# A change to a kernel

A Trainium2 kernel in raw Bass. Each change is traced through the code before it is run; then its result is given, and at the end why.

## The inputs

From the reference program:

~~~python
kernel_name = 'mk_recurrent_d2_jaxref_r4_91b905'
~~~

The reference program's inputs, by name, type and shape:

~~~text
L0_attn_x: float32 [4, 2048, 256]
L0_attn_w_qkv: float32 [768, 256]
L0_attn_w_out: float32 [256, 256]
L0_attn_b_out: float32 [256]
L0_ffn_gate_w: float32 [16, 256]
L0_ffn_We1: float32 [16, 127, 256]
L0_ffn_be1: float32 [16, 127]
L0_ffn_We3: float32 [16, 127, 256]
L0_ffn_be3: float32 [16, 127]
L0_ffn_We2: float32 [16, 255, 128]
L0_ffn_be2: float32 [16, 255]
L0_ffn_Ws1: float32 [255, 256]
L0_ffn_bs1: float32 [255]
L0_ffn_Ws3: float32 [255, 256]
L0_ffn_bs3: float32 [255]
L0_ffn_Ws2: float32 [255, 256]
L0_ffn_bs2: float32 [255]
L1_attn_W_q: float32 [256, 256]
L1_attn_W_k: float32 [256, 256]
L1_attn_W_v: float32 [256, 256]
L1_attn_W_o: float32 [256, 256]
L1_attn_gn_weight: float32 [256]
L1_attn_gn_bias: float32 [256]
L1_ffn_w_gate: float32 [704, 256]
L1_ffn_w_up: float32 [704, 256]
L1_ffn_w_down: float32 [256, 704]
~~~

## The kernel

This version passes the check below. Parts that the changes do not touch are left out, as marked.

~~~python
from contextlib import ExitStack
import math
import numpy as np
import concourse.bass as bass
from concourse import mybir
ALU = mybir.AluOpType
ACT = mybir.ActivationFunctionType
AX = mybir.AxisListType.X
F32, F16, BF16, I32 = mybir.dt.float32, mybir.dt.float16, mybir.dt.bfloat16, mybir.dt.int32
P = 128
D = 256
C = D // P
BATCH, SEQ = 4, 2048
TOK = BATCH * SEQ
TILES = TOK // P
TB = SEQ // P
G = 4
GROUPS = TILES // G
H, DH = 16, 16
E, TOPK = 16, 2
INTER = 127
# ... lines 22 to 34 left out
Y_SCALE, ST_SCALE = 2.0 ** -4, 2.0 ** -8
WS = 64.0
EPS_LN, EPS_T, EPS_DEN, EPS_GN = 1e-5, 1e-6, 1e-6, 1e-5
LAG = 2
EXPERT_TILES = 2
# ... lines 40 to 67 left out
    def __init__(self, n, slot, pair, slot4=None):
        self.n, self.slot, self.pair, self.slot4 = n, slot, pair, slot4
def done4(t):
    return t.n + 5
def done(t):
    return t.n + (LAG + 1)
def prev(t):
    return t.n + LAG
def free(t):
    return t.n + 1
# ... lines 78 to 112 left out
class Phase(ExitStack):
# ... lines 114 to 121 left out
    def sb(self, name, shape, dt=F32):
        return self.enter_context(self.nc.sbuf_tensor(f"{self.name}_{name}", shape, dt))
# ... lines 124 to 126 left out
    def sems(self, names):
        return [self.sem(n) for n in names.split()]
    def slot_sems(self, name):
        return [self.sem(f"{name}{u}") for u in range(LAG)]
def prime(eng, *sems):
    for s in sems:
        eng.sem_inc(s, LAG)
def through(eng, passed):
    eng.sem_inc(passed, 1)
def split3(pe, out, lhs, rhs, first, last):
    pairs = ((0, 0), (1, 0), (0, 1))
    for n, (a, b) in enumerate(pairs):
        mm = pe.matmul(out, lhs[a], rhs[b], start=first and n == 0, stop=last and n == 2,
                       skip_group_check=True)
    return mm
class SplitWeights:
    def __init__(self, ph, loads, jobs, stages=None):
# ... lines 144 to 146 left out
        self.const, self.hi, self.lo = ph.sems("wconst whi wlo")
# ... lines 148 to 154 left out
    def act_split(self, act):
        for stage, ready, (_, hi, _) in zip(self.stages, self.landed_at, self.jobs):
            act.wait_ge(ready, 16)
            act.activation(hi, stage[:], ACT.Copy, scale=WS).then_inc(self.hi, 1)
    def dve_split(self, dve):
        for n, (stage, (_, hi, lo)) in enumerate(zip(self.stages, self.jobs)):
            dve.wait_ge(self.hi, n + 1)
            dve.scalar_tensor_tensor(lo, stage[:], WS, hi, ALU.mult, ALU.subtract).then_inc(self.lo, 1)
# ... lines 163 to 170 left out
class Quant:
    MAGIC = 2.0 ** 22
    LEAST = 1.5 * 2.0 ** 22
    def __init__(self, ph, name, width, scale, work=None, rstep=None):
        self.width, self.blocks, self.scale_out = width, width // BLK, scale
        sb = lambda n, w, dt=F32: ph.sb(f"{name}_{n}", [P, LAG, w], dt)
# ... lines 177 to 186 left out
        (self.am, self.st, self.rs, self.v, self.mg, self.up, self.q, self.xq, self.hi, self.lo, self.filled) = (
            ph.sem(f"{name}_{n}") for n in "amax step rstep v magic up q xq hi lo filled".split())
# ... lines 189 to 220 left out
    def act_magic(self, act, t):
# ... lines 222 to 224 left out
        act.activation(self.big[:, u], self.work[u], ACT.Abs, scale=self.MAGIC).then_inc(self.mg, 1)
    def dve_round(self, dve, t):
        u = t.slot
        dve.wait_ge(self.mg, done(t))
        dve.scalar_tensor_tensor(self.work[u], self.big[:, u], self.LEAST, self.work[u],
                                 ALU.max, ALU.subtract).then_inc(self.up, 1)
    def dve_grid(self, dve, t):
        u = t.slot
        dve.wait_ge(self.up, done(t))
        dve.scalar_tensor_tensor(self.work[u], self.big[:, u], self.LEAST, self.work[u],
                                 ALU.max, ALU.subtract).then_inc(self.q, 1)
# ... lines 236 to 242 left out
    def act_hi(self, act, t, out):
        act.wait_ge(self.xq, done(t))
        act.activation(out, self.shaped(t, out), ACT.Copy, scale=self.scale_out).then_inc(self.hi, 1)
    def low(self, eng, t, hi, lo):
        eng.wait_ge(self.hi, done(t))
        if self.scale_out == 1:
            eng.tensor_tensor(lo, self.shaped(t, hi), hi, ALU.subtract).then_inc(self.lo, 1)
        else:
            eng.scalar_tensor_tensor(lo, self.shaped(t, hi), self.scale_out, hi, ALU.mult, ALU.subtract).then_inc(self.lo, 1)
# ... lines 252 to 262 left out
class QuantApart(QuantLeast):
# ... lines 264 to 272 left out
    def act_magic(self, act, t):
# ... lines 274 to 276 left out
        act.activation(self.big[:, u], self.work[u], ACT.Abs, scale=self.MAGIC).then_inc(self.mg, 1)
    def dve_grid(self, dve, t):
        u = t.slot
        dve.wait_ge(self.up, done(t))
        dve.scalar_tensor_tensor(self.big[:, u], self.big[:, u], self.LEAST, self.work[u],
                                 ALU.max, ALU.subtract).then_inc(self.q, 1)
# ... lines 283 to 289 left out
class WeightRounding:
# ... lines 291 to 294 left out
    def __init__(self, ph, ps, w_dram, ident, GU, DN):
# ... lines 296 to 302 left out
        self.s_turn, self.s_evac = ph.sems("wturn wevac")
        self.bank = ps[:, 7, :].bitcast(F16)
# ... lines 305 to 311 left out
        both = 2 * FF // P
# ... lines 313 to 361 left out
    def act_evacuate(self, act, n):
# ... lines 363 to 367 left out
        act.activation(dst, src, ACT.Copy).then_inc(self.s_evac, 1)
def phase_norm_ffn(nc, ps, x_dram, mhalf, xT_all, xq_T, GU, DN, W1, apart, loads, jobs):
    half, both, K, U = FF // 2, 2 * FF // P, 11, 2
    PAIRS = TILES // U
    with Phase(nc, "ffn") as ph:
# ... lines 373 to 380 left out
        th = ph.sb("th", [P, LAG, 2, half])
# ... lines 382 to 398 left out
        s_sum, s_sq, s_ve, s_rstd, s_shift, s_xn, s_hi, s_lo, s_pass = ph.sems(
            "sum sq ve rstd shift xn hi lo pass")
        s_up, s_th, s_h = ([ph.sem(f"{n}{k}") for k in range(2)] for n in ("up", "th", "h"))
        s_upc, s_down, s_g, s_const, s_whi, s_wlo, s_least, s_away = ph.sems("upc down g const whi wlo least away")
# ... lines 403 to 436 left out
        def _(pe):
# ... lines 438 to 455 left out
            def down(t):
                pe.wait_ge(s_hT[t.slot], landed(t))
                pe.wait_ge(s_g, prev(t))
                for c in range(both + FFC):
                    ins = pe.matmul(down_ps, hT[:, t.slot, c % both], DN[:, c], start=c == 0,
                                    stop=c == both + FFC - 1, skip_group_check=True)
# ... lines 462 to 464 left out
        def _(act):
            prime(act, s_sum, s_sq, s_xn, s_hi, *s_th, s_upc, s_g)
            fq.prime_act(act)
            nq.prime_act(act)
            def row_sums(p):
# ... lines 470 to 472 left out
                for k in range(U):
                    ins = act.activation(junk[:, k], xin[:, p.slot, k], ACT.Copy, accum_out=sums[:, p.slot, k:k + 1])
                ins.then_inc(s_sum, 1)
            def row_squares(p):
# ... lines 477 to 479 left out
                for k in range(U):
                    ins = act.activation(junk[:, k], xin[:, p.slot, k], ACT.Square, bias=away[:, p.slot, k:k + 1],
                                         accum_out=squares[:, p.slot, k:k + 1])
                ins.then_inc(s_sq, 1)
            def normalise(p):
# ... lines 485 to 487 left out
                for k in range(U):
                    ins = act.activation(xn[:, p.slot, k], xin[:, p.slot, k], ACT.Identity,
                                         scale=rstd[:, p.slot, k:k + 1], bias=shift[:, p.slot, k:k + 1])
                ins.then_inc(s_xn, 1)
            def upper(p):
                act.wait_ge(s_xn, done(p))
                act.wait_ge(s_turn[p.slot], slot_free(p))
                act.activation(x16[:, p.slot, :, 0:D], xn[:, p.slot], ACT.Copy).then_inc(s_hi, 1)
# ... lines 496 to 498 left out
            def sigmoid(k):
                def stage(t):
                    act.wait_ge(s_up[k], done(t))
                    act.wait_ge(s_h[k], free(t))
                    act.activation(th[:, t.slot, k], gate[k], ACT.Silu, scale=1 / WS).then_inc(s_th[k], 1)
                return stage
            def up_copy(t):
                act.wait_ge(s_up[0], done(t))
                act.activation(up0[:, t.slot], upp[0], ACT.Copy, scale=1 / WS).then_inc(s_upc, 1)
# ... lines 508 to 510 left out
            def output(t):
                act.wait_ge(s_down, done(t))
                out = as_float32(xq_T)[:, bass.ds(t.n, 1)].rearrange("p o d -> p (o d)")
                act.activation(out, down_ps, ACT.Silu, scale=1 / WS).then_inc(s_g, 1)
            def weights_hi(t):
                for n, job in enumerate(jobs):
                    if isinstance(t.n, int) and t.n == TILES - 9 + 6 * n:
                        act.wait_ge(s_stage[n], 16)
                        act.activation(job[1], stage, ACT.Copy, scale=WS).then_inc(s_whi, 1)
# ... lines 520 to 524 left out
        def _(dve):
            prime(dve, s_h[1])
# ... lines 527 to 533 left out
            def swish(t):
# ... lines 535 to 537 left out
                dve.scalar_tensor_tensor(h[:, u, half:FF], th[:, u, 1], 1 / WS, upp[1],
# ... lines 539 to 543 left out
            def weights_lo(t):
                for n, job in enumerate(jobs):
                    if isinstance(t.n, int) and t.n == TILES - 9 + 6 * n:
                        dve.wait_ge(s_whi, n + 1)
                        dve.scalar_tensor_tensor(job[2], stage, WS, job[1], ALU.mult, ALU.subtract).then_inc(s_wlo, 1)
# ... lines 549 to 564 left out
        def _(pool):
            prime(pool, s_ve, s_away, s_rstd, s_shift, s_lo, s_h[0])
            fq.prime_low(pool)
            nq.prime_low(pool)
            def mean(p):
                pool.wait_ge(s_sum, done(p))
                pool.wait_ge(s_sq, free(p))
                through(pool, s_pass)
                pool.tensor_scalar(away[:, p.slot], sums[:, p.slot], -1 / D, None, ALU.mult).then_inc(s_away, 1)
            def rsqrt(p):
                pool.wait_ge(s_sq, done(p))
                through(pool, s_pass)
# ... lines 577 to 583 left out
            def part_lo(p):
                pool.wait_ge(s_hi, done(p))
                pool.tensor_tensor(x16[:, p.slot, :, D:2 * D], xn[:, p.slot], x16[:, p.slot, :, 0:D],
                                   ALU.subtract).then_inc(s_lo, 1)
            def quantised_lo(p):
                nq.low(pool, p, q16[:, p.slot, :, 0:D], q16[:, p.slot, :, D:2 * D])
            def swish(t):
# ... lines 591 to 594 left out
                pool.tensor_tensor(h[:, u, 0:half], th[:, u, 0], up0[:, u], ALU.mult).then_inc(s_h[0], 1)
# ... lines 596 to 602 left out
def phase_front(nc, ps, x_dram, ident, mhalf, mhalf8, xT_all, x16_dram, gate, scores, loads, jobs, consts, w_lo, w_hi,
# ... lines 604 to 606 left out
    with Phase(nc, "front") as ph:
# ... lines 608 to 624 left out
        cnt, pad, pinc, offset = (ph.sb(n, [P, E]) for n in ("cnt", "pad", "pinc", "offset"))
        cmp, te = ph.sb("cmp", [P, EXPERT_TILES, E]), ph.sb("te", [P, EXPERT_TILES])
# ... lines 627 to 630 left out
        (s_fill, s_stats, s_mv, s_ve, s_rstd, s_shift, s_xn, s_hi, s_lo, s_tr, s_eva, s_evd, s_gate, s_m, s_z, s_exp,
         s_sum, s_rsum, s_sc) = ph.sems("fill stats mv ve rstd shift xn hi lo tr eva evd gate m z exp sum rsum sc")
        (s_step, s_hit, s_cnt, s_last, s_choice, s_share, s_beyond, s_zero, s_bout, s_bin, s_digits,
         s_word) = ph.sems("step hit cnt last choice share beyond zero bout bin digits word")
# ... lines 635 to 675 left out
        def _(pool):
            for dst, value in ((mhalf[:, 0:G], -0.5), (mhalf8[:], -0.5), (mhalf[:, G:2 * G], 0.5)):
                pool.memset(dst, value).then_inc(s_fill, 1)
            pool.wait_ge(s_fill, 3)
# ... lines 680 to 688 left out
            def part_lo(t):
                pool.wait_ge(s_hi, t.n + 1)
                pool.tensor_tensor(x16[:, t.n % 4, :, D:2 * D], xn[:, t.slot], x16[:, t.n % 4, :, 0:D],
                                   ALU.subtract).then_inc(s_lo, 1)
# ... lines 693 to 699 left out
            pool.tensor_tensor(m1[:], m1[:], w1[:], ALU.subtract).then_inc(s_share, 1)
            pool.tensor_tensor(m2[:], m2[:], w2[:], ALU.subtract).then_inc(s_share, 1)
# ... lines 702 to 711 left out
        def _(act):
            def evacuate(t):
                act.wait_ge(s_tr, t.n + 1)
                act.activation(half(t, 0), trans[t.n % 3][0], ACT.Copy).then_inc(s_eva, 1)
            def exponent(t):
                act.wait_ge(s_z, t.n + 1)
                if t.n >= LAG:
                    act.wait_ge(s_sc, t.n - 1)
                act.activation(pexp[:, t.slot], z[:, t.slot], ACT.Exp, scale=1 / WS).then_inc(s_exp, 1)
            def normalise(t):
# ... lines 722 to 724 left out
                for k in range(G):
                    ins = act.activation(xn[:, t.slot, k], xin[:, t.n % 4, k], ACT.Identity,
                                         scale=rstd[:, t.slot, k:k + 1], bias=shift[:, t.slot, k:k + 1])
                ins.then_inc(s_xn, 1)
            def part_hi(t):
# ... lines 730 to 733 left out
                act.activation(x16[:, t.n % 4, :, 0:D], xn[:, t.slot], ACT.Copy).then_inc(s_hi, 1)
# ... lines 735 to 739 left out
        def _(pe):
# ... lines 741 to 752 left out
            def route(t):
# ... lines 754 to 757 left out
                if t.n >= LAG:
                    pe.wait_ge(s_z, t.n - 1)
                for k in range(G):
                    for c in range(C):
                        xk = xT_all[:, t.n * G + k]
                        ins = split3(pe, logits[t.slot][:, k], (xk[:, c], xk[:, C + c]),
# ... lines 764 to 777 left out
        def _(dve):
# ... lines 779 to 802 left out
            def largest(t):
# ... lines 804 to 809 left out
                dve.tensor_tensor(z[:, u], logits[u], m[:, u].unsqueeze(2).to_broadcast([P, G, E]),
                                  ALU.subtract).then_inc(s_z, 1)
# ... lines 812 to 866 left out
            step(dve.tensor_tensor(cnt[:], ends, starts, ALU.subtract))
# ... lines 868 to 878 left out
            step(dve.tensor_reduce(te[:], cmp[:], AX, ALU.add))
            step(dve.tensor_scalar(te[:], te[:], float(E - 1), None, ALU.min))
            dve.scalar_tensor_tensor(digits[:, 0:1], te[:, 1:2], float(E), te[:, 0:1], ALU.mult, ALU.add).then_inc(s_digits, 1)
            step(dve.tensor_tensor(offset[:], pinc[:], pad[:], ALU.subtract))
            step(dve.tensor_tensor(offset[:], offset[:], starts, ALU.subtract))
            dve.wait_ge(s_cnt, 2)
            step(dve.tensor_tensor(pos[:], rank, count[:, 1:].rearrange("p (e n) -> p e n", n=TILES), ALU.add))
            step(dve.tensor_tensor(pos[:], pos[:], offset[:].unsqueeze(2).to_broadcast([P, E, TILES]), ALU.add))
            step(dve.tensor_tensor(cand[:], pos[:], hit16[:], ALU.mult))
            folded(ALU.max, cand, rest, b, every)
            step(dve.tensor_copy(pos_hi[:], b[:]))
            dve.wait_ge(s_share, 6)
            folded(ALU.add, cand, pos, a, every)
            step(dve.tensor_tensor(pos_lo[:], a[:], b[:], ALU.subtract))
            dve.wait_ge(s_word, 1)
            dve.tensor_copy(tile_expert[:], words)
def phase_dense(nc, ps, xT_all, w0, bias, ones2, half, kv_sum, pos_lo, pos_hi, x16_dram, slots_dram, z_dram, e_dram, E16, late, s_zeroed):
# ... lines 896 to 902 stand in the diff
        u1 = ph.sb("u1", [P, LAG, SINTER])
        rows = late[:, LAG * 2 * D * 2 + 4 * 2 * D:LAG * 2 * D * 2 + 4 * 2 * D + 4 * 2 * D * 2].bitcast(F32).rearrange(
            "p (u k d) -> p u k d", u=4, k=2)
        hs = [rows[:, u, 0] for u in range(4)]
        zs = [rows[:, (u + ZLAG) % 4, 1] for u in range(4)]
        hs16 = ph.sb("hs16", [P, 4, 2, D], F16)
        hT = ph.sb("hT", [P, 4, 2 * C, P], F16)
        x16 = late[:, LAG * 2 * D * 2:LAG * 2 * D * 2 + 4 * 2 * D].rearrange("p (u k) -> p u k", u=4)
        junk = late[:, 0:LAG * 2 * D * 2].bitcast(F32).rearrange("p (u k d) -> p u k d", u=LAG, k=2)
        sums2, se = ph.sb("sums2", [P, LAG, 2]), ph.sb("se", [P, LAG, 2])
# ... lines 913 to 920 stand in the diff
        s_ehi, s_elo = ph.sems("ehi elo")
        s_eload = [ph.sem(f"eload{u}") for u in range(4)]
        def quarter(k):
            return slice(k * EQ, min((k + 1) * EQ, EW))
        kvp = [ps[:, u, :] for u in range(LAG)]
        shp = [ps[:, 2 + u, :] for u in range(LAG)]
        sums = [ps[:, 4 + u, 0:C * (P + 2)].rearrange("p (c m) -> p c m", c=C) for u in range(2)]
        zp = [ps[:, 6 + u, 0:s2] for u in range(LAG)]
        block = ph.enter_context(nc.Block())
        @block.sync
        def _(sp):
# ... lines 932 to 935 left out
            def turn(t):
                sp.wait_ge(s_hlo, done(t))
                if t.n >= 4:
                    sp.wait_ge(s_z, t.n - 4 + LAG + 1)
                sp.dma_start_transpose(hT[:, t.n % 4], hs16[:, t.n % 4].rearrange("p k d -> p (k d)")
                                       ).then_inc(s_hT[t.n % 4], 16)
            def store(t):
                sp.wait_ge(s_zc, done(t))
                sp.wait_ge(s_time, t.n + ZLAG + LAG + 1)
                sp.dma_start(token_tiles(z_dram)[t.n], zs[t.n % 4]).then_inc(s_store[t.n % 4], 16)
            def expert_load(t):
                if t.n >= 4:
                    sp.wait_ge(s_elo, t.n - 3)
                at = quarter(t.n % 4)
                sp.dma_start(e_stage[:, t.n % 4, 0:at.stop - at.start], e_dram[t.n // 4][:, at]).then_inc(s_eload[t.n % 4], 16)
            unrolled(TILES, [(7, turn), (0, rows_in), (11, expert_load), (12, store)])
            for u in range(4):
                sp.wait_ge(s_store[u], 16 * (TILES // 4))
# ... lines 954 to 973 stand in the diff
                batch, first = t.n // TB, t.n % TB == 0
                if first and batch >= 2:
                    pe.wait_ge(s_kvadd, batch - 1)
                for c in range(C):
                    keys = [k16[:, t.slot, part, c * P:(c + 1) * P] for part in range(2)]
                    vals = [v16[:, t.slot, part, c, 0:P + 1] for part in range(2)]
                    for n, (x, y) in enumerate(((0, 0), (1, 0), (0, 1))):
                        ins = pe.matmul(sums[batch % 2][:, c, 0:P + 1], keys[x], vals[y], start=c == 0 and n == 0 and first,
                                        stop=n == 2, skip_group_check=True)
                ins.then_inc(s_kvs, 1)
            def down(t):
                pe.wait_ge(s_hT[t.slot4], 16 * (t.n // 4) + 16)
                pe.wait_ge(s_zc, free(t))
                pe.wait_ge(s_zsq, free(t))
                for c in range(C):
                    split3(pe, zp[t.slot], (hT[:, t.slot4, c], hT[:, t.slot4, C + c]),
                           (w0("s2", c, 0), w0("s2", c, 1)), c == 0, False)
                pe.matmul(zp[t.slot], ones2[:], bias("s2"), start=False, stop=True,
                          skip_group_check=True).then_inc(s_z, 1)
            unrolled(TILES, [(7, down), (3, kv_product), (0, project)], 4)
        @block.scalar
# ... lines 995 to 1000 stand in the diff
                act.wait_ge(s_kvs, free(t))
                act.activation(v16[:, u, 0, :, 0:P], kvp[u][:, D:2 * D].rearrange("p (c m) -> p c m", c=C),
                               ACT.Copy, scale=1 / WS).then_inc(s_vhi, 1)
                act.wait_ge(s_kp, free(t))
                act.activation(kr[:, u], kvp[u][:, 0:D], ACT.Relu, scale=-1 / WS).then_inc(s_kr, 1)
                act.wait_ge(s_sh, done(t))
# ... lines 1007 to 1017 stand in the diff
                act.activation(junk[:, t.slot, 0, 0:SINTER], hs[t.slot4][:, 1:D], ACT.Square,
                               accum_out=ss[t.slot]).then_inc(s_sq, 1)
            def hidden_hi(t):
                act.wait_ge(s_time, done(t))
                act.wait_ge(s_hT[t.slot4], 16 * (t.n // 4))
                act.activation(hs16[:, t.slot4, 0], hs[t.slot4], ACT.Copy).then_inc(s_hhi, 1)
            def z_out(t):
                act.wait_ge(s_z, done(t))
                act.wait_ge(s_store[t.slot4], 16 * (t.n // 4))
                act.activation(zs[t.slot4][:, 1:D], zp[t.slot], ACT.Copy, scale=1 / WS).then_inc(s_zc, 1)
                act.wait_ge(s_time, t.n + ZLAG + 1)
                act.wait_ge(s_zsq, free(t))
                act.activation(junk[:, t.slot, 1, 0:OUTW], zp[t.slot], ACT.Square, scale=1 / WS,
                               accum_out=ssz[t.slot]).then_inc(s_zsq, 1)
            def expert_hi(t):
                at = quarter(t.slot4)
                act.wait_ge(s_eload[t.slot4], 16 * (t.n // 4) + 16)
                part = E16[:, bass.ds(t.n // 4, 1), 0, at].rearrange("p o k -> p (o k)")
                act.activation(part, e_stage[:, t.slot4, 0:at.stop - at.start], ACT.Copy, scale=WS).then_inc(s_ehi, 1)
# ... lines 1037 to 1052 stand in the diff
                if not isinstance(t.n, int) or t.n >= 4:
                    dve.wait_ge(s_hhi, t.n - 4 + LAG + 1)
# ... lines 1055 to 1066 stand in the diff
            def add_sums(t):
                if t.n % TB == TB - 1:
                    dve.wait_ge(s_kvs, done(t))
                    dve.tensor_copy(kv_sum[:, t.n // TB, :, 0:P + 1], sums[t.n // TB % 2][:, :, 0:P + 1]).then_inc(s_kvadd, 1)
            def expert_lo(t):
                at = quarter(t.n % 4)
                dve.wait_ge(s_ehi, t.n + 1)
                hi, lo = (E16[:, t.n // 4, k, at] for k in range(2))
                dve.scalar_tensor_tensor(lo, e_stage[:, t.n % 4, 0:at.stop - at.start], WS, hi, ALU.mult,
                                         ALU.subtract).then_inc(s_elo, 1)
            unrolled(TILES, [(4, add_sums), (3, hidden_lo), (2, key_lo), (1, elementwise), (11, expert_lo)], 4)
        @block.gpsimd
        def _(pool):
            prime(pool, s_te, s_time)
            pool.memset(sums2[:], 0.0).then_inc(s_zfill, 1)
            pool.wait_ge(s_zfill, 1)
            def times(n):
                u, z = n % LAG, n - ZLAG
                pool.wait_ge(s_te, n + 1)
                if n < TILES:
                    pool.wait_ge(s_sq, n + LAG + 1)
                    if n >= 4:
                        pool.wait_ge(s_hlo, n - 4 + LAG + 1)
                if z >= 0:
                    pool.wait_ge(s_zsq, z + LAG + 1)
                    pool.wait_ge(s_store[z % 4], 16 * (z // 4))
                through(pool, s_pass)
                pool.tensor_scalar(se[:, u], sums2[:, u], 1.0, EPS_T, ALU.add, ALU.max).then_inc(s_te, 1)
                pool.wait_ge(s_te, n + LAG + 1)
                first = 0 if n < TILES else 1
                pool.tensor_tensor(rows[:, n % 4, first:2, 0], se[:, u, first:2], half[:, first:2], ALU.pow).then_inc(s_time, 1)
            def scatter(t):
                pool.wait_ge(s_x16[t.n % 4], 16 * (t.n // 4) + 16)
                through(pool, s_pass)
# ... lines 1101 to 1111 left out
def phase_experts(nc, ps, E16, B16, ones2, power, tile_expert, slots_dram, rows_dram, late, kv_sum, kvm16, blocks, heads):
# ... lines 1113 to 1115 left out
    with Phase(nc, "experts") as ph:
        gT = ph.sb("gT", [P, 3, 2 * C, 2 * U, P], F16)
        th, u1 = ph.sb("th", [P, LAG, U, INTER]), ph.sb("u1", [P, LAG, U, INTER])
# ... lines 1119 to 1127 left out
        (s_up, s_th, s_u, s_s, s_sq, s_te, s_time, s_hhi, s_hlo, s_down, s_oc, s_osq, s_teo, s_one, s_pass,
         s_step) = ph.sems("up th u s sq te time hhi hlo down oc osq teo one pass step")
# ... lines 1130 to 1135 left out
        def _(sp):
# ... lines 1137 to 1144 left out
            def turn_hidden(t):
                sp.wait_ge(s_hlo, done(t))
# ... lines 1147 to 1158 left out
        def _(pool):
            prime(pool, s_time)
            pool.wait_ge(s_one, 1)
            def times(n):
                u, o = n % LAG, n - OLAG
                if n < count:
                    pool.wait_ge(s_te, n + LAG + 1)
                    if n >= 4:
                        pool.wait_ge(s_hlo, n - 4 + LAG + 1)
# ... lines 1168 to 1170 left out
                through(pool, s_pass)
# ... lines 1172 to 1176 left out
        def _(pe):
            prime(pe, s_up, s_down)
# ... lines 1179 to 1192 left out
            def project(t):
                pe.wait_ge(s_gT[t.slot4 // 2 % 3], 16 * (t.n // 6) + 16)
                pe.wait_ge(s_s, free(t))
                for k in range(U):
                    e = held["project"][k]
                    w = lambda part, at, n: E16[:, bass.ds(e, 1), part, at:at + n].rearrange("p o n -> p (o n)")
                    for c in range(C):
                        split3(pe, hp[t.slot][:, k], (rowsT(t, c, k), rowsT(t, C + c, k)),
                               (w(0, c * up, up), w(1, c * up, up)), c == 0, False)
                    ins = pe.matmul(hp[t.slot][:, k], ones2[:], B16[:, bass.ds(e * EB, up)], start=False, stop=True,
                                    skip_group_check=True)
                ins.then_inc(s_up, 1)
            def down(t):
                pe.wait_ge(s_hT[t.slot4 % 4], 16 * (t.n // 4) + 16)
                pe.wait_ge(s_osq, free(t))
                for k in range(U):
                    e = held["down"][k]
                    w = lambda part: E16[:, bass.ds(e, 1), part, C * up:C * up + OUTW].rearrange("p o n -> p (o n)")
                    split3(pe, op[t.slot][:, k], (hT[:, t.slot4 % 4, 0, k], hT[:, t.slot4 % 4, 1, k]), (w(0), w(1)), True, False)
                    ins = pe.matmul(op[t.slot][:, k], ones2[:], B16[:, bass.ds(e * EB + up, OUTW)], start=False,
                                    stop=True, skip_group_check=True)
# ... lines 1214 to 1216 left out
        def _(act):
            prime(act, s_th, s_hhi, s_oc, s_osq)
            def gate(t):
                act.wait_ge(s_up, done(t))
                act.wait_ge(s_u, free(t))
                act.activation(th[:, t.slot], hp[t.slot][:, :, 0:INTER], ACT.Tanh, scale=0.5 / WS).then_inc(s_th, 1)
            def hidden_hi(t):
                act.wait_ge(s_time, done(t))
                act.wait_ge(s_hT[t.slot4], 16 * (t.n // 4))
                act.activation(hs16[:, t.slot4, 0], hs[t.slot4], ACT.Copy).then_inc(s_hhi, 1)
            def output(t):
# ... lines 1228 to 1231 left out
                act.activation(os[t.slot4][:, :, 1:D], op[t.slot], ACT.Copy, scale=1 / WS).then_inc(s_oc, 1)
                for k in range(U):
                    ins = act.activation(junk_o[:, t.slot, k, 0:OUTW], op[t.slot][:, k], ACT.Square, scale=1 / WS,
# ... lines 1235 to 1238 left out
        def _(dve):
            prime(dve, s_u, s_s, s_sq, s_hlo, s_te, s_teo)
# ... lines 1241 to 1250 left out
            dve.tensor_tensor(kvm16[:, :, 1], masked[:], kvm16[:, :, 0], ALU.subtract)
            def square(t):
                dve.wait_ge(s_s, done(t))
                dve.wait_ge(s_te, free(t))
# ... lines 1255 to 1260 left out
            def hidden_clamp(t):
                dve.wait_ge(s_sq, done(t))
                dve.wait_ge(s_time, free(t))
                dve.tensor_scalar(se[:, t.slot, 0], ss[:, t.slot], 1.0, EPS_T, ALU.add, ALU.max).then_inc(s_te, 1)
# ... lines 1265 to 1268 left out
            def hidden(t):
                u = t.slot
                dve.wait_ge(s_th, done(t))
                dve.scalar_tensor_tensor(u1[:, u], th[:, u], 1.0, hp[u][:, :, 0:INTER], ALU.add, ALU.mult).then_inc(s_u, 1)
                dve.wait_ge(s_u, done(t))
                if not isinstance(t.n, int) or t.n >= 4:
                    dve.wait_ge(s_hhi, t.n - 4 + LAG + 1)
                dve.scalar_tensor_tensor(hs[t.slot4][:, :, 1:width], u1[:, u], 0.5 / WS / WS, hp[u][:, :, INTER:up],
                                         ALU.mult, ALU.mult).then_inc(s_s, 1)
            def hidden_lo(t):
                dve.wait_ge(s_hhi, done(t))
                dve.tensor_tensor(hs16[:, t.slot4, 1], hs[t.slot4], hs16[:, t.slot4, 0], ALU.subtract).then_inc(s_hlo, 1)
# ... lines 1281 to 1285 left out
def phase_attend_combine(nc, ps, xT_all, wq, B_out, ones2, ident, kvm16, x_dram, w_fp4, GU, DN, z_dram, rows_dram,
                         w_lo, w_hi, pos_lo, pos_hi, x1_dram):
    U, ROWS, SECOND, OUTS = 2, 6, 2, 3
    N, count = U * P, TILES // U
    with Phase(nc, "both") as ph:
        qe, qp = (ph.sb(n, [P, LAG, C, N]) for n in "qe qp".split())
# ... lines 1292 to 1297 left out
        s_q, s_qn, s_qe, s_qp, s_qhi, s_qlo, s_num, s_den, s_rden, s_o, s_ohi, s_olo, s_out, s_log = ph.sems(
            "q qn qe qp qhi qlo num den rden o ohi olo out log")
# ... lines 1300 to 1307 left out
        headsq, ss, diff, norm = (small(n) for n in "headsq ss diff norm".split())
# ... lines 1309 to 1314 left out
        s_fill, s_grow, s_growth, s_first, s_sqr, s_diff, s_max, s_norm = ph.sems("fill grow growth first sqr diff max norm")
        s_weight, s_ob, s_y1, s_y2, s_y3, s_gate, s_sg, s_x1 = ph.sems("weight ob y1 y2 y3 gate sg x1")
# ... lines 1317 to 1374 left out
        def _(pe):
            prime(pe, s_q, s_num, s_out)
            def queries(t):
                x = xT_all[:, t.n * U:(t.n + 1) * U]
                pe.wait_ge(s_qp, free(t))
                for j in range(C):
                    for c in range(C):
                        w = [wq("q", c, part, j * P, P) for part in range(2)]
                        for n, (a, b) in enumerate(((0, 0), (1, 0), (0, 1))):
                            ins = pe.matmul(qps[t.slot][:, j], w[a], x[:, :, b * C + c], start=c == 0 and n == 0 and j == 0,
                                            stop=c == C - 1 and n == 2, skip_group_check=True)
                ins.then_inc(s_q, 1)
            def numerators(t):
# ... lines 1388 to 1390 left out
                for k in range(U):
                    for c in range(C):
                        kv = [kvm16[:, t.n // (TB // U), part, c] for part in range(2)]
                        for n, (a, b) in enumerate(((0, 0), (1, 0), (0, 1))):
                            ins = pe.matmul(nps[:, k, c], q16[:, t.slot, a, c, k * P:(k + 1) * P], kv[b],
                                            start=c == 0 and n == 0, stop=n == 2, skip_group_check=True)
                ins.then_inc(s_num, 1)
            def output(t):
# ... lines 1399 to 1401 left out
                for k in range(U):
                    for c in range(C):
                        split3(pe, ops[t.n % OUTS][:, k], (oT[:, t.slot, k, c], oT[:, t.slot, k, C + c]),
                               (wq("out", c, 0), wq("out", c, 1)), c == 0, False)
                    ins = pe.matmul(ops[t.n % OUTS][:, k], ones2[:], B_out[:], start=False, stop=True,
                                    skip_group_check=True)
# ... lines 1408 to 1415 left out
        def _(pool):
            prime(pool, s_olo)
            pool.memset(power[:], -0.5).then_inc(s_fill, 1)
            pool.wait_ge(s_fill, 1)
            def out_lo(t):
                pool.wait_ge(s_ohi, done(t))
                pool.tensor_tensor(o16[:, t.slot, :, 1], o[:, t.slot], o16[:, t.slot, :, 0], ALU.subtract).then_inc(s_olo, 1)
# ... lines 1423 to 1455 left out
        def _(act):
            prime(act, s_qn, s_qe, s_qhi, s_ohi)
            weights.fq.prime_act(act)
            act.wait_ge(s_log, 1)
            def negative(t):
                act.wait_ge(s_q, done(t))
                act.wait_ge(s_qp, free(t))
                act.activation(qe[:, t.slot], qps[t.slot], ACT.Relu, scale=-1 / WS).then_inc(s_qn, 1)
                act.wait_ge(s_qn, done(t))
                act.activation(qe[:, t.slot], qe[:, t.slot], ACT.Exp, scale=-1.0, bias=log_ws[:]).then_inc(s_qe, 1)
            def query_hi(t):
                act.wait_ge(s_qp, done(t))
                act.wait_ge(s_num, free(t))
                act.activation(q16[:, t.slot, 0], qp[:, t.slot], ACT.Copy, scale=1 / WS).then_inc(s_qhi, 1)
            def out_hi(t):
# ... lines 1471 to 1473 left out
                act.activation(o16[:, t.slot, :, 0], o[:, t.slot], ACT.Copy).then_inc(s_ohi, 1)
            def second_weighted(t):
                act.wait_ge(s_gb[t.n % SECOND], G * lap(t, SECOND))
                for g in range(G):
                    n = t.n * G + g
                    rows = ob[:, t.n % SECOND, g]
                    ins = act.activation(rows, rows, ACT.Copy, scale=w_hi[:, n:n + 1])
# ... lines 1481 to 1488 left out
            def gate(t, i):
                act.wait_ge(s_norm, i - 1)
                for g in range(G):
                    ins = act.activation(y[:, t.n % ROWS, g], y[:, t.n % ROWS, g], ACT.Silu,
                                         scale=norm[:, (i - 1) % LAG, 2, g:g + 1])
# ... lines 1494 to 1523 left out
        def _(dve):
            prime(dve, s_qp, s_qlo, s_den, s_rden, s_o)
            dve.memset(log_ws[:], float(np.log(WS))).then_inc(s_log, 1)
# ... lines 1527 to 1532 left out
            def query_lo(t):
# ... lines 1534 to 1536 left out
                dve.scalar_tensor_tensor(q16[:, u, 1], qp[:, u], 1 / WS, q16[:, u, 0], ALU.mult, ALU.subtract).then_inc(s_qlo, 1)
# ... lines 1538 to 1585 left out
            def result(t, half):
# ... lines 1587 to 1589 left out
                dve.scalar_tensor_tensor(rows, ops[pair % OUTS], 1 / WS, rows, ALU.mult, ALU.mult).then_inc(s_sg, 1)
# ... lines 1591 to 1595 left out
            def inner(i):
                u = i % LAG
                pairs = [(k, group(i - 1 - k)) for k in (1, 2) if group(i - 1 - k)]
                for k, t in pairs:
                    dve.wait_ge((s_y2, s_y3)[k - 1], t.n + 1)
                    time = y[:, t.n % ROWS, :, 0]
# ... lines 1602 to 1607 left out
                dve.tensor_tensor(diff[:, u, which], headsq[:, u, which], ss[:, u, which], ALU.subtract).then_inc(s_diff, 1)
# ... lines 1609 to 1639 left out
def prime_wrap(eng, *sems):
    for s in sems:
        eng.sem_inc(s, WRAP)
def phase_retention(nc, ps, xT_all, w1, tables, ident, ystat, yT_all, late):
    parity, causal, kdecay, qdecay, sdecay, keep_state = tables
    DIAG, U = 2 * D + DH, 3
    with Phase(nc, "ret") as ph:
# ... lines 1647 to 1659 left out
        (s_fill, s_zero, s_kv, s_q, s_vhi, s_vlo, s_kd, s_qd, s_kdhi, s_kdlo, s_qhi, s_qlo, s_turn, s_kx, s_u, s_t0, s_r1,
         s_t1, s_r0, s_sthi, s_stlo, s_s, s_p, s_phi, s_plo, s_y, s_yev, s_stat, s_pass, s_spass) = ph.sems(
# ... lines 1662 to 1678 left out
        def _(sp):
            def spread(t):
                sp.wait_ge(s_y, ago(t, 3))
                through(sp, s_spass)
                sp.wait_ge(s_vlo, after(t))
# ... lines 1684 to 1691 left out
        def _(pe):
            prime_wrap(pe, s_kv, s_q, s_turn, s_u, s_s, s_y)
            def scores(t):
# ... lines 1695 to 1701 left out
                for c in range(C):
                    for s in range(SUBS):
                        for n, (a, b) in enumerate(passes):
                            for r in range(4):
                                rows = slice(32 * r, 32 * r + 32)
                                col = (s * C + c) * SUB
                                ins = pe.matmul(sps[:, r, col:col + SUB],
# ... lines 1709 to 1711 left out
                                                skip_group_check=True)
                ins.then_inc(s_s, 1)
# ... lines 1714 to 1723 left out
            def updates(t):
                pe.wait_ge(s_vhi, after(t))
                pe.wait_ge(s_vlo, after(t))
# ... lines 1727 to 1739 left out
                ins.then_inc(s_u, 1)
# ... lines 1741 to 1769 left out
            def project(t):
                x = xT_all[:, bass.ds(t.n, 1)].rearrange("p o c m -> p (o c) m")
                pe.wait_ge(s_vlo, ago(t, 3))
# ... lines 1773 to 1791 left out
        def _(act):
            prime_wrap(act, s_vhi, s_kdhi, s_qhi, s_kx, s_phi, s_sthi, s_yev)
            act.wait_ge(s_zero, 2)
            def keep_result(t):
                act.wait_ge(s_y, after(t))
                act.activation(yT_all[:, bass.ds(t.n, 1)].rearrange("p o c m -> p (o c) m"), yps, ACT.Copy,
                               scale=1 / Y_SCALE).then_inc(s_yev, 1)
            def values(t):
                u = t.slot4
                act.wait_ge(s_kv, after(t))
                act.wait_ge(s_u, ago(t, 3))
# ... lines 1803 to 1808 left out
            def keys_T(t):
                act.wait_ge(s_turn, after(t))
                act.wait_ge(s_s, ago(t, 3))
# ... lines 1812 to 1816 left out
            def keys_hi(t):
                act.wait_ge(s_kd, after(t))
                act.wait_ge(s_u, ago(t, 3))
                act.wait_ge(s_turn, ago(t, 3))
                act.activation(kd16[:, t.slot4, 0], kd[:, t.slot4], ACT.Copy).then_inc(s_kdhi, 1)
            def queries_hi(t):
                act.wait_ge(s_qd, after(t))
                act.wait_ge(s_y, ago(t, 3))
                act.activation(q16[:, t.slot4, 0], qd[:, t.slot4], ACT.Copy).then_inc(s_qhi, 1)
            def scores_hi(t):
                act.wait_ge(s_p, after(t))
                act.wait_ge(s_y, ago(t, 3))
                act.activation(p16[:, t.slot4, 0], pm[:, t.slot4], ACT.Copy).then_inc(s_phi, 1)
# ... lines 1830 to 1916 left out
def phase_output(nc, ps, ystat, gn, blocks32, mhalf, yT_all, w1, x1_dram, g1_all, out_dram, late):
    BC, ROWS, TURNED = BATCH * C, 6, 3
    with Phase(nc, "out") as ph:
# ... lines 1920 to 1998 left out
        def _(act):
            act.wait_ge(s_affine, 1)
            def normalise(t):
# ... lines 2002 to 2005 left out
                for c in range(C):
                    ins = act.activation(yn[:, u, c], yT_all[:, t.n * G:(t.n + 1) * G, c], ACT.Identity,
                                         scale=affine[:, 0, b * C + c:b * C + c + 1], bias=affine[:, 1, b * C + c:b * C + c + 1])
# ... lines 2009 to 2023 left out
def program(nc, a):
# ... lines 2025 to 2030 left out
    with Phase(nc, "all") as keep:
        ps = keep.enter_context(nc.psum_tensor("ps", [P, 8, 512], F32))
        ident = keep.sb("ident", [P, P], F16)
        ones2 = keep.sb("ones2", [P, P], F16)
# ... lines 2035 to 2042 left out
        with Phase(nc, "moe0") as keep0:
# ... lines 2044 to 2048 left out
            with Phase(nc, "l0") as l0:
# ... lines 2050 to 2055 left out
                with Phase(nc, "l0moe") as l0moe:
# ... lines 2057 to 2059 left out
                    def bias(name):
                        at, width = BIAS[name]
                        return B16[:, at:at + width]
                    def w0(name, c, part, lo=0, n=None):
                        at, width = PACK[name]
                        return W[:, c, part, at + lo:at + lo + (width if n is None else n)]
# ... lines 2066 to 2115 left out
        phase_norm_ffn(nc, ps, x1_dram, mhalf, xT_all, xq_T, GU, DN, W1, apart, [(dst, a[name]) for dst, name in tables],
                       [(a["w_pack1"][c], W1[:, c, 0], W1[:, c, 1]) for c in range(C)])
# ... lines 2118 to 2120 left out
def host_layout(i):
# ... lines 2122 to 2167 left out
    ones2 = np.zeros((P, P), np.float16)
    ones2[0] = ones2[32] = 1
# ... lines 2170 to 2182 left out
~~~

## The check

Each version is built for the chip and then run in the instruction-level simulator with its race detector on. The run must end, and the outputs must be finite and agree with the reference within bounds. A version can fail by a data race, a semaphore race, a deadlock, NaN or inf, wrong values, a read of memory that it has not written, or a refusal by the build. The simulator fills memory that was never written with NaN and refuses most reads of bytes that still belong to an earlier tile. The race detector takes semaphore waits and drains, with what follows from them, as order. Queue order serves between TensorE's matmuls and transposes, except in the row-tile case below; on another engine it does not order a compute instruction's write after an earlier compute instruction's read, whatever the distance. It also counts as data races, when nothing orders them, two engines on one PSUM bank and 32-partition quadrant, reads included; two matmuls from different row tiles of one tiling mode into one bank and quadrant; and two Pool instructions in which different Q7 cores both read or both write the same 16 partitions, the cores being counted from each operand's start partition. A wait on an engine's compute instruction covers its earlier compute instructions. Most reads of SBUF or PSUM bytes last written under another tensor's name are refused, padding included.

## Change 1, to the kernel above

~~~diff
--- before.py
+++ after.py
@@ -896,7 +896,8 @@
     s13, s2 = 2 * SINTER, OUTW
     ZLAG = 6
     with Phase(nc, "dense") as ph:
-        ke, kr, kp, kmax = (ph.sb(n, [P, LAG, D]) for n in "ke kr kp kmax".split())
+        ke, kr, kp = (ph.sb(n, [P, LAG, D]) for n in "ke kr kp".split())
+        offset, lift = ph.sb("offset", [P, s13]), ph.sb("lift", [P, 1])
         k16 = ph.sb("k16", [P, LAG, 2, D], F16)
         v16 = ph.sb("v16", [P, LAG, 2, C, P + 2], F16)
         th = ph.sb("th", [P, LAG, SINTER])
@@ -913,8 +914,8 @@
         ss = [sums2[:, u, 0:1] for u in range(LAG)]
         ssz = [sums2[:, (u + ZLAG) % LAG, 1:2] for u in range(LAG)]
         (s_kv, s_sh, s_ke, s_kr, s_vhi, s_th, s_vlo, s_kp, s_u, s_s, s_khi, s_sq, s_klo, s_time, s_hhi, s_hlo,
-         s_kvs, s_kvadd, s_z, s_zc, s_zsq, s_fill, s_pass, s_te, s_zfill, s_kmax) = ph.sems(
-            "kv sh ke kr vhi th vlo kp u s khi sq klo time hhi hlo kvs kvadd z zc zsq fill pass te zfill kmax")
+         s_kvs, s_kvadd, s_z, s_zc, s_zsq, s_fill, s_pass, s_te, s_zfill, s_given, s_kept, s_laid) = ph.sems(
+            "kv sh ke kr vhi th vlo kp u s khi sq klo time hhi hlo kvs kvadd z zc zsq fill pass te zfill given kept laid")
         s_hT, s_x16, s_scat = ([ph.sem(f"{n}{u}") for u in range(4)] for n in ("hT", "x16", "scat"))
         s_store = [ph.sem(f"store{u}") for u in range(4)]
         e_stage = ph.sb("e_stage", [P, 4, EQ])
@@ -954,20 +955,22 @@
         @block.tensor
         def _(pe):
             prime(pe, s_kv, s_sh, s_kvs, s_z)
-            pe.wait_ge(s_fill, 2)
+            pe.wait_ge(s_fill, 3)
+            for u in range(LAG):
+                ins = pe.matmul(shp[u][:, 0:s13], ones2[:], bias("s13"), start=True, stop=True, skip_group_check=True)
+            ins.then_inc(s_given, 1)
             def xk(t, c):
                 x = xT_all[:, bass.ds(t.n, 1)].rearrange("p o c m -> p (o c) m")
                 return x[:, c], x[:, C + c]
             def project(t):
-                pe.wait_ge(s_kmax, free(t))
+                pe.wait_ge(s_kp, free(t))
                 for c in range(C):
                     ins = split3(pe, kvp[t.slot], xk(t, c), (w0("kv", c, 0), w0("kv", c, 1)), c == 0, c == C - 1)
                 ins.then_inc(s_kv, 1)
-                pe.wait_ge(s_s, free(t))
+                pe.wait_ge(s_laid, free(t))
                 for c in range(C):
-                    split3(pe, shp[t.slot][:, 0:s13], xk(t, c), (w0("s13", c, 0), w0("s13", c, 1)), c == 0, False)
-                pe.matmul(shp[t.slot][:, 0:s13], ones2[:], bias("s13"), start=False, stop=True,
-                          skip_group_check=True).then_inc(s_sh, 1)
+                    ins = split3(pe, shp[t.slot][:, 0:s13], xk(t, c), (w0("s13", c, 0), w0("s13", c, 1)), False, c == C - 1)
+                ins.then_inc(s_sh, 1)
             def kv_product(t):
                 pe.wait_ge(s_klo, done(t))
                 pe.wait_ge(s_vlo, done(t))
@@ -995,6 +998,7 @@
         def _(act):
             prime(act, s_vhi, s_ke, s_kr, s_th, s_khi, s_sq, s_hhi, s_zc, s_zsq)
             act.wait_ge(s_zfill, 1)
+            act.wait_ge(s_fill, 3)
             def nonlinear(t):
                 u = t.slot
                 act.wait_ge(s_kv, done(t))
@@ -1007,11 +1011,11 @@
                 act.wait_ge(s_u, free(t))
                 act.activation(th[:, u], shp[u][:, 0:SINTER], ACT.Tanh, scale=0.5 / WS).then_inc(s_th, 1)
                 act.wait_ge(s_kr, done(t))
-                act.activation(ke[:, u], kr[:, u], ACT.Exp, scale=-1.0).then_inc(s_ke, 1)
+                act.activation(ke[:, u], kr[:, u], ACT.Exp, scale=-1.0, bias=lift[:]).then_inc(s_ke, 1)
             def key_hi(t):
                 act.wait_ge(s_kp, done(t))
                 act.wait_ge(s_kvs, free(t))
-                act.activation(k16[:, t.slot, 0], kp[:, t.slot], ACT.Copy).then_inc(s_khi, 1)
+                act.activation(k16[:, t.slot, 0], kp[:, t.slot], ACT.Copy, scale=1 / WS).then_inc(s_khi, 1)
                 act.wait_ge(s_s, done(t))
                 act.wait_ge(s_time, free(t))
                 act.wait_ge(s_sq, free(t))
@@ -1037,16 +1041,20 @@
             pipeline(act, TILES, [(8, z_out), (3, hidden_hi), (2, key_hi), (1, nonlinear), (10, expert_hi)], 4)
         @block.vector
         def _(dve):
-            prime(dve, s_vlo, s_kmax, s_kp, s_u, s_s, s_klo, s_hlo)
+            prime(dve, s_vlo, s_kp, s_u, s_s, s_klo, s_hlo)
             dve.memset(v16[:, :, 0, :, P:P + 2], 1.0).then_inc(s_fill, 1)
             dve.memset(v16[:, :, 1, :, P:P + 2], 0.0).then_inc(s_fill, 1)
-            dve.wait_ge(s_fill, 2)
+            dve.memset(lift[:], math.log(WS)).then_inc(s_fill, 1)
+            dve.wait_ge(s_fill, 3)
+            dve.wait_ge(s_given, 1)
+            dve.tensor_copy(offset[:], shp[1][:, 0:s13]).then_inc(s_kept, 1)
+            dve.wait_ge(s_kept, 1)
+            prime(dve, s_laid)
             def elementwise(t):
                 u = t.slot
                 dve.wait_ge(s_kr, done(t))
                 dve.scalar_tensor_tensor(v16[:, u, 1, :, 0:P], kvp[u][:, D:2 * D].rearrange("p (c m) -> p c m", c=C),
                                          1 / WS, v16[:, u, 0, :, 0:P], ALU.mult, ALU.subtract).then_inc(s_vlo, 1)
-                dve.scalar_tensor_tensor(kmax[:, u], kvp[u][:, 0:D], 1 / WS, kr[:, u], ALU.mult, ALU.add).then_inc(s_kmax, 1)
                 dve.wait_ge(s_th, done(t))
                 dve.scalar_tensor_tensor(u1[:, u], th[:, u], 1.0, shp[u][:, 0:SINTER], ALU.add, ALU.mult).then_inc(s_u, 1)
                 dve.wait_ge(s_u, done(t))
@@ -1055,12 +1063,16 @@
                 dve.scalar_tensor_tensor(hs[t.slot4][:, 1:D], u1[:, u], 0.5 / WS / WS, shp[u][:, SINTER:s13],
                                          ALU.mult, ALU.mult).then_inc(s_s, 1)
                 dve.wait_ge(s_ke, done(t))
-                dve.wait_ge(s_kmax, done(t))
                 dve.wait_ge(s_khi, free(t))
-                dve.tensor_tensor(kp[:, u], kmax[:, u], ke[:, u], ALU.add).then_inc(s_kp, 1)
+                dve.wait_ge(s_klo, free(t))
+                dve.scalar_tensor_tensor(kp[:, u], kvp[u][:, 0:D], 0.0, ke[:, u], ALU.max, ALU.add).then_inc(s_kp, 1)
+                if t.n + LAG < TILES:
+                    dve.wait_ge(s_s, done(t))
+                    dve.tensor_copy(shp[u][:, 0:s13], offset[:]).then_inc(s_laid, 1)
             def key_lo(t):
                 dve.wait_ge(s_khi, done(t))
-                dve.tensor_tensor(k16[:, t.slot, 1], kp[:, t.slot], k16[:, t.slot, 0], ALU.subtract).then_inc(s_klo, 1)
+                dve.scalar_tensor_tensor(k16[:, t.slot, 1], kp[:, t.slot], 1 / WS, k16[:, t.slot, 0], ALU.mult,
+                                         ALU.subtract).then_inc(s_klo, 1)
             def hidden_lo(t):
                 dve.wait_ge(s_hhi, done(t))
                 dve.tensor_tensor(hs16[:, t.slot4, 1], hs[t.slot4], hs16[:, t.slot4, 0], ALU.subtract).then_inc(s_hlo, 1)
~~~

### Trace

1. The diff, hunk by hunk.
 - SBUF: `kmax` [P, 2, 256] fp32 goes. `offset` [P, s13] and `lift` [P, 1] arrive.
 - Semaphores: `s_kmax` goes. `s_given`, `s_kept`, `s_laid` arrive.
 - PE: the fill wait becomes 3. Two bias matmuls with start=True go into `shp[0]` and `shp[1]` (banks 2, 3). `project` waits `s_kp` for `kvp` (banks 0, 1) and `s_laid` for `shp`, and its `shp` matmuls use start=False throughout.
 - ACT: it waits `s_fill` 3. Exp gains `bias=lift[:]`, and the high half of the key gains `scale=1 / WS`.
 - DVE: it fills `lift`, saves `shp[1]` in `offset`, primes `s_laid` late, drops `kmax`, builds `kp` from PSUM and copies `offset` back into `shp[u]`. `key_lo` scales by 1/WS.

2. Space and names. `kmax` was 2048 bytes per partition. `hs[t.slot4][:, 1:D]` is 255 wide and is fed by `shp[u][:, SINTER:s13]`, so SINTER = 255 and s13 = 510. `offset` is then 2040 bytes and `lift` 4, so growth is negligible. The semaphore string has 28 names for 28 targets, and the visible lists bring the phase to 50. Width 510 fp32 is 2040 bytes, inside one bank.

3. Start-up. DVE issues three memsets, each adding 1 to `s_fill`, so the waits at 3 need all of them. PE then writes both banks and puts `s_given` on the second matmul. DVE waits `s_given` 1, copies `shp[1]`, waits `s_kept` 1, then adds 2 to `s_laid`. Could PE's `project(1)` overwrite bank 3 during the copy? It needs `s_laid` ≥ 2, which exists only after `s_kept`. Could `project(0)` collide there? It uses bank 0 before its `s_laid` wait and bank 2 after it. There is no cycle: PE's `s_given` depends only on the memsets, and ACT waits only on those and on `s_zfill` from Pool. ACT primes its semaphores before its waits.

4. Are the bias bytes present that early? `bias("s13")` and `ones2` were read by the old `project(0)` with no load wait on PE beyond `s_fill`, while the fill memsets touch only `v16`. Nothing inside the phase ordered those operands before, so they must be complete at phase entry. The new matmuls lie behind the same entry and `s_fill`. The loading lines themselves are left out.

5. Do the written bits allow start=False after a VectorE write? The Trainium skill's page "PSUM — Partial Sum Buffer" says that VectorE writes neither set nor clear the bits, and that a matmul without the first flag adds where the bit is set. Its warning is that the seed is lost where an earlier first flag left the bit clear. Here the opening matmul, with start=True, sets columns 0:510 on all 128 partitions. Every later matmul with a start flag in this phase names another bank: `kvp` 0 and 1, `sums` 4 and 5, `zp` 6 and 7. Banks 2 and 3 receive only start=False, so their bits remain set to tile 63. Setting stop does nothing to the bits.

6. Values in `shp`. Tiles 0 and 1 add their products to the bias left by PE. Tiles 2 to 63 add to `offset`, an fp32 copy of that bias; both banks got the same matmul, so copying bank 3 serves bank 2. Each copy replaces the whole 0:510 range, so nothing accumulates from tile to tile.

7. Counts of `s_laid`. PE waits `free(t)` = t + 1: tile 0 needs 1 and tile 1 needs 2, both from the priming. Tile 2 needs 3, which is tile 0's copy into bank 2. Tile 33 needs 34, which is tile 31's copy into bank 3. Tile 63 needs 64. Copies run for t = 0 to 61, giving 2 + 62 = 64, so the last wait is met exactly. The Python test `t.n + LAG < TILES` needs an integer. `add_sums` in the same `unrolled` call indexes a Python list with `t.n // TB % 2`, so the indices there are integers.

8. Can the copy into `shp[u]` overtake a reader? Its readers are ACT's tanh, DVE's `u1` and DVE's `hs`. DVE waited `s_th, done(t)` before `u1`, and directly before the copy `dve.wait_ge(s_s, done(t))` waits for `hs`, which covers the earlier `u1`. PE's write of tile t came before tanh through `s_sh`. PE's next write waits for the copy. ACT's tanh of t + 1 is in the other bank. This closes races and collisions in banks 2 and 3.

9. Is `kvp` held long enough? Tile 2 on PE waits `s_kp` ≥ 3, and two of that are priming, so `kp(0)` has finished. `kp` is now the last reader. The earlier `v16` low read is on the same engine and is covered. DVE had waited `s_kr, done(t)`, which covers ACT's reads `v16` high and `kr`. That wait also keeps DVE and ACT off bank u together.

10. Lost orders from `s_kmax`.
 - `kp[u]` at t overwrites bytes read by `key_hi(t-2)` and `key_lo(t-2)`. `s_khi, free(t)` covers the former, and the new `s_klo, free(t)` covers the DVE read that queue order would not.
 - `kr[u]` is rewritten after ACT waits `s_kp, free(t)`. `kp(t-2)` had waited `s_ke`, which closes the Exp read of `kr`. The same wait protects `ke[u]`.
 - `v16` high at t overwrites bytes read by the `v16` low instruction of t - 2. ACT waits `s_kv, done(t)`, whose PE work waited `kp(t-2)`, later on DVE than that read.
 - `u1[u]` at t follows the `hs` read of t - 2. The `s_u` wait of t - 1 comes after that read on DVE and covers it.
 - `k16` high waits `s_kvs, free(t)`, and `kv_product(t-2)` waited `s_klo`, so the low part's read is finished.

11. Could the later `kvp` release deadlock? At PE trip 10: `down(3)`, `kv_product(7)`, `project(10)`. `project(10)` needs `kp(8)`, on DVE trip 9 after `add_sums(5)`, `hidden_lo(6)` and `key_lo(7)`. `key_lo(7)` needs `key_hi(7)`, ACT trip 9, which needs `kp(7)` and product 5 from PE trip 8. `kp(8)` also needs `ke(8)`, from ACT trip 9, whose input is `project(8)`. ACT's `z_out(1)` needs `down(1)`, PE trip 8. `add_sums` needs product 5 at most, trip 8. `kp(8)` needs `klo(6)`, issued on DVE trip 8. Everything points to earlier work. At t = 0 and 1 the priming of `s_klo`, `s_khi` and `s_kp` meets the waits.

12. Arithmetic of the keys. `kr` = max(-k, 0) with k = kvp/64. Exp gives exp(-kr + ln 64) = 64·exp(min(k, 0)). `kp` = max(64k, 0) + that = 64·(max(k, 0) + exp(min(k, 0))), 64 times the old value. High = fp16(kp/64) and low = kp/64 - high, so `kv_product` sees the old scale. Is `kp` used at another place? The printed users are `key_hi` and `key_lo`, both rescaled. Exp cannot overflow, since its argument is at most ln 64.

13. Operand legality. The new `kp` instruction has one PSUM input and one SBUF input. The copy into PSUM is fp32, which the PSUM page permits. `lift` is a per-partition fp32 bias written under its own name before ACT's `s_fill` wait opens. `offset` is read only after `s_kept`. DVE's priming of `s_laid` and the copies' increments come from the same engine, the priming first.

14. Weighing. No fault was met. The riskiest access is the DVE rewrite of `shp[u]` followed by start=False matmuls. `dve.wait_ge(s_s, done(t))` and `pe.wait_ge(s_laid, free(t))` order it, and the initial start=True matmuls set its bits. The remaining doubt sits in left-out lines, such as another use of `s_fill`. The forecast is a pass.

Verdict before the run: it passes the check (chance of passing: 90 in 100).

### Result

The version passed the check. It also gave the right result on a Trainium2 chip.

## Why change 1 passed

A near version failed with a data race:

~~~text
PsumBankConflict: PSUM bank conflict (core 0): DVE READ(ps) and the earlier PE WRITE(ps) both use PSUM bank 3, partitions 0-31, and nothing orders them: the earlier instruction is PE instruction #666 and engine DVE is only synchronized with PE instructions through #647.
Prior Instruction I-2537 :  PE Matmult wait:S[dense_laid]>=2 out=[dt.float32@ps_set+1536:[[4096, 128], [1, 510]]] in=[dt.float16@l0moe_W_set+528:[[5172, 128], [1, 510]], dt.float16@all_xT_all_set+512:[[32768, 128], [1, 128]]] start_tensor_calc=False stop_tensor_calc=False tile_size=(128, 128) tile_position=(0, 0) 
[cut]
~~~

From that version to this one:

~~~diff
--- before.py
+++ after.py
@@ -1042,5 +1042,5 @@
         @block.vector
         def _(dve):
-            prime(dve, s_vlo, s_laid, s_kp, s_u, s_s, s_klo, s_hlo)
+            prime(dve, s_vlo, s_kp, s_u, s_s, s_klo, s_hlo)
             dve.memset(v16[:, :, 0, :, P:P + 2], 1.0).then_inc(s_fill, 1)
             dve.memset(v16[:, :, 1, :, P:P + 2], 0.0).then_inc(s_fill, 1)
@@ -1050,4 +1050,5 @@
             dve.tensor_copy(offset[:], shp[1][:, 0:s13]).then_inc(s_kept, 1)
             dve.wait_ge(s_kept, 1)
+            prime(dve, s_laid)
             def elementwise(t):
                 u = t.slot
~~~

The easiest place to break is start-up. DVE saves the bias with `dve.tensor_copy(offset[:], shp[1][:, 0:s13])` from PSUM bank 3, and `project(1)` on PE soon accumulates into that bank. PE is held there only by `pe.wait_ge(s_laid, free(t))`, which is 2 for tile 1. `prime(dve, s_laid)` supplies those 2 and stands after `dve.wait_ge(s_kept, 1)`, so the copy has finished first.

The near version listed `s_laid` in the first `prime` on DVE, so the count was 2 before the copy. Its message names PE I-2537, `wait:S[dense_laid]>=2`, writing 510 columns of bank 3. DVE is synchronised only through PE #647, while the write is #666. The DVE reader is not printed; it is likely the `offset` copy. `s_given` orders that copy after the bias matmuls, but orders nothing against `project(1)`. The message, with the page's check, states the rule: two engines on one bank and quadrant need an order.

In the loop, `dve.wait_ge(s_s, done(t))` precedes each rewrite, and 2 + 62 increments meet the last wait of 64. The PSUM page of the Trainium skill supplies the other rule: VectorE writes leave the written bits alone. The opening `start=True` matmuls set them, so `start=False` adds to the copied bias.

The trace in hindsight. Step 3 decided it: it asked whether `project(1)` could overwrite bank 3 during the copy and closed this with `s_laid` ≥ 2, "which exists only after `s_kept`". That is the pair of lines the near version got wrong. Step 14 ranked the later rewrite of `shp[u]` as the riskiest access; steps 5, 7 and 8 close that place, with the count 64 recounted correctly.

Step 4 inferred from the old `project(0)`, with the loading lines left out, that the bias is present at entry, and step 7 inferred integer indices from `add_sums`. The pass settles both for the simulator, along with the doubt about another use of `s_fill`. The chip run gave the right result too.

To carry over. When a semaphore that frees a PSUM bank is primed, check that the priming comes after the completion of any start-up read of that bank, not merely ahead of the loop.
